# A change to a kernel

A Trainium2 kernel in raw Bass. Each change is traced through the code before it is run; then its result is given, and at the end why.

## The kernel

This version passes the check below. Parts that the changes do not touch are left out, as marked.

~~~python
from contextlib import ExitStack, contextmanager
import numpy as np
import concourse.bass as bass
from concourse import mybir
F32 = mybir.dt.float32
BF16 = mybir.dt.bfloat16
I32 = mybir.dt.int32
I16 = mybir.dt.int16
ALU = mybir.AluOpType
ACT = mybir.ActivationFunctionType
AX = mybir.AxisListType
P = 128
D = 64
DE = 16
T = 4
GE = T * P
SLOTS = 4
ATT = 2 * D + DE
# ... lines 19 to 21 left out
PAD = 2 * GE
# ... lines 23 to 28 left out
def at_least(eng, sem, value):
    if not isinstance(value, int) or value > 0:
        eng.wait_ge(sem, value)
def steps(eng, n, body, unroll=SLOTS, end=0, fill=None, filled=0):
    rounds = n // unroll
# ... lines 34 to 41 left out
    if loop_fill > 1:
        with eng.Fori(1, loop_fill) as r:
            one(r, True)
    if loop_fill < rounds - end:
        with eng.Fori(loop_fill, rounds - end) as r:
            one(r, False)
    for r in range(rounds - end, rounds):
        one(r, fill is not None and r < filled)
def before(g, k, r, by=1):
    return (g - by, (k - by) % SLOTS, r if k >= by else r - 1)
def after(g, k, r):
    return (g + 1, (k + 1) % SLOTS, r if k < SLOTS - 1 else r + 1)
def stage(f, lag, n, g, k, r, unroll=SLOTS):
    if not isinstance(g, int) or 0 <= g - lag < n:
        f(g - lag, (k - lag) % unroll, r + (k - lag) // unroll)
def pipeline(eng, n, body, late, unroll=SLOTS, fill=None, filled=0):
    steps(eng, n, body, unroll, end=1, fill=fill, filled=filled)
    for g in range(n, n + late):
        body(g, g % unroll, g // unroll)
def one_ahead(eng, n, *stages):
    def body(*at):
        for f, lag in stages:
            stage(f, lag, n, *at, unroll=2)
    for f, lag in stages:
# ... lines 66 to 71 stand in the diff
    eng.nop(nofuse=True)
def bcast(ap, axis, n):
    a = ap.unsqueeze(axis)
    shape = list(a.shape)
    shape[axis] = n
    return a.broadcast_to(shape)
ROWS = {}
for _name, _n in (("att", D), ("bias", D), ("gamma", D), ("beta", D), ("b2_l1", D), ("w_att2", ATT), ("b_att2", 1),
                  ("ln_g", 2 * D), ("ln_b", 2 * D), ("b2_l3", D), ("eps", 1)):
    ROWS[_name] = slice(ROWS["_end"] if ROWS else 0, (ROWS["_end"] if ROWS else 0) + _n)
    ROWS["_end"] = ROWS[_name].stop
def program(nc, x, src, dst, ea16, ea64, rowvec, wtab0, w_e, wtab1, w2, wtab2, watt_e, wgru, bgru, w1, w3, out):
    N, E = x.shape[0], src.shape[0]
    NBLK = -(-N // P)
    NB = NBLK + NBLK % 2
    assert E % (P * SORT_T) == 0 and NB < P and D == x.shape[1]
    NG = (E + NBLK * (GE - 1)) // GE
    NG = -(-NG // AHEAD) * AHEAD
    EPP = E // P
    last_rows = N - P * (NBLK - 1)
    with ExitStack() as top:
        def dram(name, shape, dt=F32):
            return nc.dram_tensor(name, shape, dt).ap()
        def sb_in(ctx, name, shape, dt=F32):
            return ctx.enter_context(nc.sbuf_tensor(name, shape, dt))
        def ps_in(ctx, name, shape, dt=F32):
            return ctx.enter_context(nc.psum_tensor(name, shape, dt))
        held = []
        def sem_in(ctx, name):
            held.append(nc.alloc_semaphore(name))
            return held[-1]
# ... lines 103 to 113 left out
        key16 = dram("key16", (E + PAD,), I16)
        lastp = dram("lastp", (E + PAD,), I32)
        startp = dram("startp", (E + PAD,))
        eap = dram("eap", (E + PAD, DE))
# ... lines 118 to 123 left out
        ident = sb("ident", [P, P])
        iota_n = sb("iota_n", [P, P])
        ones = sb("ones", [P, P])
        identb = sb("identb", [P, P], BF16)
        iota_b = sb("iota_b", [P, P], BF16)
        pcol = sb("pcol", [P, 1])
        X = sb("X", [P, NB, D])
# ... lines 131 to 135 left out
        PTW = (NB + 1) * 3 * ATT
        raw = sb("PT", [P, PTW], BF16)
        KEPT = 4 * EPP
        assert (NB + 1) * 3 * D + 2 * SORT_T * REC * 2 <= PTW - KEPT and NB * 2 * D * 2 <= PTW - KEPT
        def lent(at, n, dt):
            per = 1 if dt is F32 or dt is I32 else 2
            return raw[:, 2 * at:2 * at + 2 * n // per].bitcast(dt)
        posf = lent((PTW - KEPT) // 2, EPP, F32)
        kk = raw[:, PTW - 2 * EPP:PTW].bitcast(I16).rearrange("p (c j) -> p c j", j=2)
# ... lines 145 to 154 left out
        with phase() as ctx:
# ... lines 156 to 160 left out
            s_id, s_x, s_fill, s_dma, s_ones, s_cast = (sem_in(ctx, n) for n in (
# ... lines 162 to 164 left out
            def _(pool):
                pool.memset(ident[:], 0.0).then_inc(s_id, 1)
                pool.wait_ge(s_id, 1)
                pool.affine_select(out=ident[:], in_=ident[:], compare_op=ALU.not_equal, fill=1.0, base=0,
                                   pattern=[[-1, P]], channel_multiplier=1).then_inc(s_id, 1)
                pool.iota(ii[:], [[1, P]], base=0, channel_multiplier=0).then_inc(s_id, 1)
                pool.iota(pi[:], [[0, 1]], base=0, channel_multiplier=1).then_inc(s_id, 1)
            @block.vector
            def _(dve):
                dve.memset(X[:], 0.0).then_inc(s_x, 1)
                dve.memset(z16[:], 0.0).then_inc(s_fill, 1)
                dve.memset(fk[:, 0:8], FAR).then_inc(s_fill, 1)
                dve.memset(fk[:, 8:16], 0).then_inc(s_fill, 1)
                dve.memset(fk16[:], FAR16).then_inc(s_fill, 1)
                dve.memset(ones[:], 1.0).then_inc(s_ones, 1)
                dve.wait_ge(s_id, 4)
                dve.tensor_copy(pcol[:], pi[:]).then_inc(s_cast, 1)
                dve.tensor_copy(iota_n[:], ii[:]).then_inc(s_cast, 1)
                dve.tensor_copy(iota_b[:], ii[:]).then_inc(s_cast, 1)
                dve.tensor_copy(identb[:], ident[:]).then_inc(s_cast, 1)
            @block.sync
            def _(sp):
                sp.dma_start(rows[:], rowvec.partition_broadcast(P)).then_inc(s_dma, 16)
                sp.wait_ge(s_x, 1)
                sp.dma_start(X[:, 0:NBLK - 1, :], x[0:P * (NBLK - 1), :].rearrange("(b p) d -> p b d", p=P)).then_inc(s_dma, 16)
# ... lines 190 to 196 stand in the diff
                sp.dma_start(srcp[E:E + PAD].rearrange("(p c) -> p c", p=P), fk[:, 8:16]).then_inc(s_dma, 16)
                sp.dma_start(eap[E:E + PAD, :].rearrange("(p c) d -> p (c d)", p=P), z16[:]).then_inc(s_dma, 16)
# ... lines 199 to 214 stand in the diff
            jd = sb_in(ctx, "jd", [P, P])
            giota_i = sb_in(ctx, "giota_i", [P, NG], I32)
            giota = sb_in(ctx, "giota", [P, NG])
# ... lines 218 to 236 stand in the diff
            s_rz, s_rm, s_rec = (sem_in(ctx, n) for n in ("record_zeroed", "record_marked", "records_set"))
            n_rec = -(-NG * T // RUN)
            with nc.Block() as block:
                @block.sync
                def _(sp):
                    sp.dma_start(keys[0], dst.rearrange("(p c) -> p c", p=P)).then_inc(s_k, 16)
                    sp.dma_start(keys[1], src.rearrange("(p c) -> p c", p=P)).then_inc(s_k, 16)
# ... lines 244 to 308 stand in the diff
                        do(dve.tensor_copy(gf, gi[:, o, :]))
                        do(dve.tensor_tensor_scan(gend, gf, gf, 0.0, ALU.add, ALU.bypass))
                        do(dve.scalar_tensor_tensor(pad, gf, float(GE), c, ALU.mult, ALU.subtract))
                        do(dve.tensor_tensor(at, gend, gf, ALU.subtract))
                        do(dve.tensor_scalar(at, at, float(GE), None, ALU.mult))
                        do(dve.tensor_tensor_reduce(jd[:], gend, ident[:], 1.0, 0.0, ALU.mult, ALU.add, cols[:, o, 0:1]))
                        do(dve.tensor_tensor_reduce(jd[:], pad, ident[:], 1.0, 0.0, ALU.mult, ALU.add, cols[:, o, 1:2]))
                        do(dve.tensor_scalar(past[:, o, :], giota[:], cols[:, o, 0:1], None, ALU.is_ge))
                    dve.memset(jd[:], 1.0).then_inc(s_past, 1)
                    nt = 0
                    for o in range(2):
                        for c in range(NSL):
                            a, b = 512 * c, min(NG, 512 * c + 512)
                            nt += 1
                            dve.wait_ge(s_psg, nt)
                            at_least(dve, s_tab, nt - 1)
                            do(dve.tensor_scalar(fo[:, a:b], ps_g[:, nt % 2, 0:b - a], float(NB), None, ALU.min))
                            if o == 0:
                                do(dve.tensor_scalar(base_node[:, 0, a:b], fo[:, a:b], float(P), None, ALU.mult))
                            dve.tensor_copy(blk[:, o, a:b], fo[:, a:b]).then_inc(s_tab, 1)
                    dve.wait_ge(s_tab, 2 * NSL)
                    for c in range(NSL):
                        a, b = 512 * c, min(NG, 512 * c + 512)
                        nt += 1
                        dve.wait_ge(s_psg, nt)
# ... lines 334 to 364 stand in the diff
                        for c in range(NSL):
                            a, b = 512 * c, min(NG, 512 * c + 512)
                            nt += 1
# ... lines 368 to 373 stand in the diff
            lent = SLOTS * T * sum(width for _, width in buffers) <= NB * D
            for name, width in buffers:
                size = SLOTS * T * width
                views.append(H[:].rearrange("p b d -> p (b d)")[:, used:used + size].rearrange("p (k t c) -> p k t c", k=SLOTS, t=T)
                             if lent else sb_in(ctx, name, [P, SLOTS, T, width]))
                used += size
            return views
        def chain(eng, sem):
            n = 0
            def do(ins):
                nonlocal n
                n += 1
                ins.then_inc(sem, 1)
                eng.wait_ge(sem, n)
            return do
        def layer_input(layer):
            with phase() as ctx:
                st = sb_in(ctx, f"ln_stat{layer}", [P, 4, NB])
                epsc = sb_in(ctx, f"ln_eps{layer}", [P, 1])
                s_v, s_var, s_std = (sem_in(ctx, f"{n}{layer}") for n in ("ln_steps", "ln_var_ready", "ln_std_ready"))
                sq = room[:, 0:NB, 0:D]
                with nc.Block() as block:
                    @block.vector
                    def _(dve):
# ... lines 398 to 403 left out
                        dve.tensor_reduce(st[:, 1, :], sq, AX.X, ALU.add).then_inc(s_var, 1)
# ... lines 405 to 414 left out
        def node_tables(layer, weights, width, n_gather, table, fold=False):
            n_pt = width - n_gather
            PT = PT2 if layer == 2 else PT1
            with phase() as ctx:
# ... lines 419 to 425 left out
                s_w, s_one, s_fold, s_hb, s_t, s_hT, s_mm, s_st, s_p0, s_r, s_p1, s_pt = (sem_in(ctx, f"{n}{layer}") for n in (
                    "weights_landed", "ones_row", "weights_folded", "block_copied", "block_turned", "turned_copied", "rows_ready", "rows_staged",
                    "first_part", "first_rest", "second_part", "rows_kept"))
                s_out = [sem_in(ctx, f"rows_stored{layer}_{k}") for k in range(2)]
                with nc.Block() as block:
# ... lines 431 to 433 left out
                        def body(b, k, r):
                            sp.wait_ge(s_st, b + 1)
                            settle(sp)
                            sp.dma_start(table[bass.ds(b * P, P), :], staged[:, k, :]).then_inc(s_out[k], 16)
# ... lines 438 to 441 left out
                    def _(dve):
                        dve.memset(hT[D:D + 1, :, :], 1.0).then_inc(s_one, 1)
                        if fold:
                            dve.wait_ge(s_w, 16)
                            dve.tensor_tensor(w[0:D, D:2 * D], w[0:D, D:2 * D], w[0:D, 0:D], ALU.subtract).then_inc(s_fold, 1)
# ... lines 447 to 449 left out
                        def keep(b, k, r):
# ... lines 451 to 456 left out
                            dve.tensor_tensor(rest[:], ps_w[:, k, n_gather:width], part[0], ALU.subtract).then_inc(s_r, 1)
# ... lines 458 to 461 left out
                            dve.tensor_tensor(part[2], rest[:], part[1], ALU.subtract).then_inc(s_pt, 1)
                        one_ahead(dve, NB, (copy, -1), (keep, 0))
                    @block.tensor
                    def _(pe):
# ... lines 466 to 468 left out
                        def body(b, k, r):
                            pe.wait_ge(s_hb, b + 1)
                            at_least(pe, s_hT, b - 1)
                            settle(pe)
                            pe.transpose(ps_t[0:D, k, 0:P], hb[:, k, :], ident[:]).then_inc(s_t, 1)
                            pe.wait_ge(s_hT, b + 1)
                            at_least(pe, s_st, b - 1)
                            at_least(pe, s_pt, b - 1)
                            pe.matmul(ps_w[:, k, 0:width], hT[:, k, :], w[:], start=True, stop=True).then_inc(s_mm, 1)
# ... lines 478 to 480 left out
                        def body(b, k, r):
                            act.wait_ge(s_t, b + 1)
                            at_least(act, s_mm, b - 1)
                            act.copy(hT[0:D, k, :], ps_t[0:D, k, 0:P]).then_inc(s_hT, 1)
                            act.wait_ge(s_mm, b + 1)
                            at_least(act, s_out[k], r * 16)
                            act.copy(staged[:, k, :], ps_w[:, k, 0:n_gather]).then_inc(s_st, 1)
                        steps(act, NB, body, 2)
        def attention(layer, order, table, heads, width, we, n_val):
            R = table.shape[1]
            PT = PT2 if layer == 2 else PT1
            VC = n_val // heads + 1
# ... lines 493 to 496 left out
            with phase() as ctx:
                def sbl(name, shape, dt=F32):
                    return sb_in(ctx, f"{name}{layer}", shape, dt)
                def seml(name):
                    return sem_in(ctx, f"{name}{layer}")
# ... lines 502 to 529 left out
                sel = sbl("sel", [2 * heads, heads, P], BF16)
                junk = sbl("junk", [P, 2, T, P], BF16)
# ... lines 532 to 538 left out
                V = sbl("V", [P, T, heads, VC])
# ... lines 540 to 557 left out
                s_lb = [seml(f"scores_spread{h}_") for h in range(heads)]
# ... lines 559 to 563 left out
                with nc.Block() as block:
                    @block.sync
                    def _(sp):
# ... lines 567 to 569 left out
                        def body(g, k, r):
# ... lines 571 to 575 left out
                            if layer == 0:
# ... lines 577 to 579 left out
                                sp.dma_start(ea[:, k], eap[bass.ds(e, GE), :].rearrange("(p t) c -> p t c", p=P)).then_inc(s_ld[k], 16)
# ... lines 581 to 609 left out
                    def _(dve):
# ... lines 611 to 619 left out
                        def onehot(g, k, r):
# ... lines 621 to 624 left out
                            for t in range(T):
                                ins = dve.tensor_scalar(ohb[:, q, t, :], iota_b[:], lo[:, t:t + 1], None, ALU.is_equal)
# ... lines 627 to 632 left out
                        def scores(g, k, r):
# ... lines 634 to 643 left out
                            else:
# ... lines 645 to 647 left out
                                for b in range(banks):
                                    ts = slice(b * tpb, (b + 1) * tpb)
                                    ins = dve.tensor_tensor(z[:, ts, :], zv[b], G[:, k, ts, 0:width], ALU.add)
# ... lines 651 to 736 left out
                    def _(pe):
                        pe.wait_ge(s_w, 16 * T)
                        pe.wait_ge(s_sel, 1)
                        def turn(g, k, r):
# ... lines 741 to 743 left out
                            for t in range(T):
                                mm = pe.transpose(ps_oh[:, t, :], ohb[:, q, t, :], identb[:])
# ... lines 746 to 752 left out
                            mm = pe.transpose(ps_ea[0:T * DE, 0:P], ea[:, k], ident[:])
                            mm.then_inc(s_eaP, 1)
                        def turn_scores(g, k, r):
                            pe.wait_ge(s_lp, g + 1)
                            at_least(pe, s_lTc, g)
                            for t in range(T):
                                mm = pe.transpose(ps_lT[0:2 * heads, t * P:(t + 1) * P], lgp[:, t].rearrange("p a h -> p (a h)"), identb[:])
# ... lines 760 to 774 left out
                        def key_rows(g, k, r):
                            blk_g = pe.value_load(blk[0:1, order, bass.ds(g, 1)], min_val=0, max_val=NB)
                            pe.wait_ge(s_ohN, g + 1)
                            for t in range(T):
                                for i in range(3):
                                    mm = pe.matmul(zv[t // tpb][:, t % tpb, :], ohN[:, k, t, :], PT[:, bass.ds(blk_g, 1), i, 0:width].rearrange("p a c -> p (a c)"),
                                                   start=False, stop=(i == 2 and t % tpb == tpb - 1))
                            mm.then_inc(s_z, 1)
                        def edge_maxima(g, k, r):
# ... lines 784 to 786 left out
                            for t in range(T):
                                for i in range(2):
                                    mm = pe.matmul(ps_m[:, t * heads:(t + 1) * heads], ohN[:, k, t, :], mnp[:, i], start=(i == 0), stop=(i == 1))
                            mm.then_inc(s_me, 1)
                        def node_sums(g, k, r):
# ... lines 792 to 794 left out
                            for t in range(T):
                                mm = pe.matmul(ps_a[:, 0:heads * VC], oh[:, k, t, :], V[:, t].rearrange("p h c -> p (h c)"),
# ... lines 797 to 802 left out
                        def body(*at):
                            stage(spread_first, 1, NG, *at)
                            stage(node_sums, 2, NG, *at)
                            stage(feature_rows, -1, NG, *at)
                            stage(turn_scores, 0, NG, *at)
                            stage(spread_others, 1, NG, *at)
                            stage(key_rows, -1, NG, *at)
                            stage(edge_maxima, 1, NG, *at)
                            stage(turn, -2, NG, *at)
# ... lines 812 to 816 left out
                    def _(act):
# ... lines 818 to 831 left out
                        def kept(g, k, r):
                            act.wait_ge(s_g[k], (r + 1) * (16 * T))
                            at_least(act, s_V, g - SLOTS + 1)
                            settle(act)
                            act.copy(Gv[:, k], G[:, k]).then_inc(s_kept, 1)
# ... lines 837 to 877 left out
        def source_attention():
            U = AHEAD
            R, width, v0 = ATT + D, ATT, ATT
            VC = D + 1
            PT = PT2
            att = rows[:, ROWS["w_att2"]]
            tpb = T // 2
            with phase() as ctx:
# ... lines 886 to 901 left out
                hi = sbl("hi", [P, T], BF16)
                junk = sbl("junk", [P, GE], BF16)
# ... lines 904 to 929 left out
                with nc.Block() as block:
# ... lines 931 to 952 left out
                        def body(*at):
                            stage(edges, 0, NG, *at, unroll=U)
                            stage(keys_out, 1, NG, *at, unroll=U)
                            stage(keys_in, 2, NG, *at, unroll=U)
# ... lines 957 to 960 left out
                        def body(g, k, r):
                            pool.wait_ge(s_ld[k], (r + 1) * 16)
                            at_least(pool, s_acc, g - SLOTS + 1)
                            settle(pool)
                            for t in range(T):
                                pool.indirect_dma_start(G[:, k % SLOTS, t, 0:R], None, tab2,
                                                        bass.IndirectOffsetOnAxis(ap=rs[:, k, t, 1:2], axis=0)).then_inc(s_g[k % SLOTS], 16)
                        steps(pool, NG, body, unroll=U)
                    @block.vector
                    def _(dve):
# ... lines 971 to 980 left out
                        def scores(g, k, r):
# ... lines 982 to 985 left out
                            for b in range(2):
                                ts = slice(b * tpb, (b + 1) * tpb)
                                ins = dve.tensor_tensor(z[:, ts, :], zv[b], G[:, k % SLOTS, ts, 0:width], ALU.add)
# ... lines 989 to 1098 left out
                        def body(*at):
                            stage(feature_rows, -1, NG, *at, unroll=U)
                            stage(turn, -2, NG, *at, unroll=U)
                            stage(spread, 0, NG, *at, unroll=U)
                            stage(key_rows, -1, NG, *at, unroll=U)
                            stage(edge_maxima, 0, NG, *at, unroll=U)
                            stage(node_sums, 1, NG, *at, unroll=U)
# ... lines 1106 to 1145 left out
                        def body(*at):
                            stage(high_part, 0, NG, *at, unroll=U)
                            stage(turned, -2, NG, *at, unroll=U)
                            stage(local_keys, -5, NG, *at, unroll=U)
                            stage(features, -5, NG, *at, unroll=U)
                            stage(penalty, -1, NG, *at, unroll=U)
                            stage(rescale, 0, NG, *at, unroll=U)
                            stage(weights, 0, NG, *at, unroll=U)
# ... lines 1154 to 1203 left out
        def segment_max():
            with phase() as ctx:
# ... lines 1206 to 1216 left out
                S = sb_in(ctx, "m_S", [D, 2, GE])
# ... lines 1218 to 1231 left out
                PT = PT1
# ... lines 1233 to 1252 left out
                        def body(g, k, r):
                            stage(edges, 0, NG, g, k, r)
                            stage(resets, 1, NG, g, k, r)
# ... lines 1256 to 1258 left out
                        def body(g, k, r):
                            at_least(pool, s_z, g - SLOTS + 1)
                            pool.wait_ge(s_ld[k], (r + 1) * (16 * N_LOADS))
                            settle(pool)
                            for t in range(T):
                                pool.indirect_dma_start(G[:, k, t, :], None, tab1,
                                                        bass.IndirectOffsetOnAxis(ap=idx[:, k, t, :], axis=0)).then_inc(s_g[k], 16)
# ... lines 1266 to 1304 left out
                        def body(*at):
                            stage(add, 0, NG, *at)
                            stage(onehots, -2, NG, *at)
                            stage(scan, 1, NG, *at)
                            stage(last_edges, 0, NG, *at)
                            stage(keep, 2, NG, *at)
# ... lines 1311 to 1352 left out
                        def body(*at):
                            stage(turn_hidden, 1, NG, *at)
                            stage(turn_scanned, 2, NG, *at)
                            stage(key_rows, 0, NG, *at)
                            stage(messages, 1, NG, *at)
                            stage(values, 2, NG, *at)
# ... lines 1359 to 1374 left out
                        def body(*at):
                            stage(hidden_turned, 1, NG, *at)
                            stage(scanned, 2, NG, *at)
                            stage(relu, 0, NG, *at)
                        filler.first(act)
                        pipeline(act, NG, body, 2, fill=lambda k, r: filler.keys(act, k, r), filled=filler.rounds - 1)
        def segment_sum():
            with phase() as ctx:
                rs = sb_in(ctx, "g_rs", [P, SLOTS, T, REC], I32)
                ea = rs[:].bitcast(F32)[:, :, :, EA64:EA64 + D]
                G = sb_in(ctx, "g_G", [P, SLOTS, T, D])
# ... lines 1386 to 1398 left out
                        def body(g, k, r):
                            at_least(sp, s_e, g - SLOTS + 1)
                            at_least(sp, s_lo, g - SLOTS + 1)
                            settle(sp)
                            at_least(sp, s_g[k], r * (16 * T))
                            settle(sp)
                            sp.dma_start(rs[:, k], rec[bass.ds(g * GE, GE), :].rearrange("(p t) c -> p t c", p=P)).then_inc(s_ld[k], 16)
# ... lines 1406 to 1408 left out
                        def body(g, k, r):
                            at_least(pool, s_z, g - SLOTS + 1)
                            pool.wait_ge(s_ld[k], (r + 1) * 16)
                            settle(pool)
                            for t in range(T):
                                pool.indirect_dma_start(G[:, k, t, :], None, tab3,
                                                        bass.IndirectOffsetOnAxis(ap=rs[:, k, t, 1:2], axis=0)).then_inc(s_g[k], 16)
# ... lines 1416 to 1438 left out
                        def body(g, k, r):
                            group(g, k, r)
                            if not (isinstance(g, int) and g == 0):
                                keep(g - 1, (k - 1) % SLOTS, r if k else r - 1)
# ... lines 1443 to 1455 left out
                        def body(*at):
                            stage(features, -1, NG, *at)
                            stage(relu, 0, NG, *at)
# ... lines 1459 to 1462 left out
                        def body(g, k, r):
                            q = k % 2
                            pe.wait_ge(s_oh, g + 1)
                            pe.wait_ge(s_zr, g + 1)
                            at_least(pe, s_done, g - 1)
                            for t in range(T):
                                mm = pe.matmul(ps_a[:, q, 0:D], oh[:, q, t, :], zr[:, q, t, :], start=(t == 0), stop=(t == T - 1))
                            mm.then_inc(s_acc, 1)
# ... lines 1471 to 1605 left out
                        def body(b, k, r):
                            pe.wait_ge(s_cp, b * 2 + 2)
                            at_least(pe, s_hmT, b - 1)
                            pe.transpose(ps_t[:, k, 0:P], hm[:, k, :], ident[:]).then_inc(s_t, 1)
                            pe.wait_ge(s_hmT, b + 1)
                            at_least(pe, s_pre, b - 1)
                            pe.matmul(ps_w[:, k, 0:4 * D], hmT[:, k], w[:], start=True, stop=False)
                            pe.matmul(ps_w[:, k, 0:4 * D], ones[0:2, :], bias[:], start=False, stop=True).then_inc(s_mm, 1)
# ... lines 1614 to 1807 left out
~~~

## The check

Each version is built for the chip and then run in the instruction-level simulator with its race detector on. The run must end, and the outputs must be finite and agree with the reference within bounds. A version can fail by a data race, a semaphore race, a deadlock, NaN or inf, wrong values, a read of memory that it has not written, or a refusal by the build. The simulator fills memory that was never written with NaN and refuses most reads of bytes that still belong to an earlier tile. The race detector takes semaphore waits and drains, with what follows from them, as order. Queue order serves between TensorE's matmuls and transposes, except in the row-tile case below; on another engine it does not order a compute instruction's write after an earlier compute instruction's read, whatever the distance. It also counts as data races, when nothing orders them, two engines on one PSUM bank and 32-partition quadrant, reads included; two matmuls from different row tiles of one tiling mode into one bank and quadrant; and two Pool instructions in which different Q7 cores both read or both write the same 16 partitions, the cores being counted from each operand's start partition. A wait on an engine's compute instruction covers its earlier compute instructions. Most reads of SBUF or PSUM bytes last written under another tensor's name are refused, padding included.

## Change 1, to the kernel above

~~~diff
--- before.py
+++ after.py
@@ -66,6 +66,16 @@
         if lag < 0:
             f(0, 0, 0)
     pipeline(eng, n, body, max(0, *(lag for _, lag in stages)), unroll=2)
+def by_two(eng, n, body):
+    rounds = n // 2
+    for j in range(min(2, n)):
+        body(j, j % 2)
+    if rounds > 2:
+        with eng.Fori(1, rounds - 1) as i:
+            for u in range(2):
+                body(i * 2 + u, u)
+    for j in range(max(2, 2 * (rounds - 1)), n):
+        body(j, j % 2)
 def is_group(g, n):
     return isinstance(g, int) and g == n
 def settle(eng):
@@ -190,7 +200,6 @@
                 sp.dma_start(X[0:last_rows, NBLK - 1, :], x[P * (NBLK - 1):N, :]).then_inc(s_dma, 16)
                 sp.dma_start(keyp[1:1 + E].rearrange("(a b) -> a b", a=16), dst.rearrange("(a b) -> a b", a=16)).then_inc(s_dma, 16)
                 sp.dma_start(srcp[0:E].rearrange("(a b) -> a b", a=16), src.rearrange("(a b) -> a b", a=16)).then_inc(s_dma, 16)
-                sp.dma_start(eap[0:E, :].rearrange("(a b) d -> a (b d)", a=64), ea16.rearrange("(a b) d -> a (b d)", a=64)).then_inc(s_dma, 16)
                 sp.wait_ge(s_fill, 4)
                 sp.dma_start(keyp[1 + E:1 + E + PAD].rearrange("(p c) -> p c", p=P), fk[:, 0:8]).then_inc(s_dma, 16)
                 sp.dma_start(keyp[0:1].rearrange("(p c) -> p c", p=1), fk[0:1, 0:1]).then_inc(s_dma, 16)
@@ -199,16 +208,40 @@
                 sp.dma_start(lastp[E:E + PAD].rearrange("(p c) -> p c", p=P), fk[:, 0:8]).then_inc(s_dma, 16)
                 sp.dma_start(startp[E:E + PAD].rearrange("(p c) -> p c", p=P), fk[:, 8:16].bitcast(F32)).then_inc(s_dma, 16)
                 sp.dma_start(key16[E:E + PAD].rearrange("(p c) -> p c", p=P), fk16[:]).then_inc(s_dma, 16)
-                sp.wait_ge(s_dma, 16 * 13)
+                sp.wait_ge(s_dma, 16 * 12)
         with phase() as ctx:
+            BR = P // 3
+            NR = -(-NBLK // BR)
+            K3 = 3 * BR
+            per = [min(BR, NBLK - BR * i) for i in range(NR)]
+            assert EPP <= 3584 and NR <= 3
+            chunks = [(a, min(EPP, a + 512)) for a in range(0, EPP, 512)]
+            cut = -(-len(chunks) // 2)
+            halves = [h for h in (chunks[:cut], chunks[cut:]) if h]
             keys = [lent(o * EPP, EPP, I32) for o in range(2)]
             ki = lent(2 * EPP, EPP, I32)
-            hi = [raw[:, (6 + o) * EPP:(7 + o) * EPP] for o in range(2)]
-            mask = sb_in(ctx, "mask", [P, EPP], I16)
-            junk = mask[:].bitcast(BF16)
-            tri = sb_in(ctx, "tri", [P, P])
-            first = sb_in(ctx, "first", [P, P])
-            cnt = sb_in(ctx, "cnt", [P, 2, P])
+            below = [lent(o * EPP, EPP, F32) for o in range(NR)]
+            hi = raw[:, 6 * EPP:7 * EPP]
+            mask = sb_in(ctx, "mask", [P, 2, EPP], BF16)
+            dig = [raw[:, (7 + i) * EPP:(8 + i) * EPP] for i in range(2)] + [sb_in(ctx, "dig2", [P, EPP], BF16)[:]]
+            assert 9 * EPP <= PTW - KEPT
+            key16s = mask[:, 0].bitcast(I16)
+            prevk = posf.bitcast(I32)
+            nextk = raw[:, PTW - 2 * EPP:PTW].bitcast(I32)
+            piece = prevk
+            band = sb_in(ctx, "band", [P, 2 * K3], BF16)
+            sel_f = sb_in(ctx, "sel_f", [P, BR])
+            sel = sb_in(ctx, "sel", [P, BR], BF16)
+            pick = sb_in(ctx, "pick", [P, BR])
+            own = sb_in(ctx, "own", [P, BR])
+            sub_f = sb_in(ctx, "sub_f", [P, P])
+            sub = sb_in(ctx, "sub", [P, P], BF16)
+            digit = sb_in(ctx, "digit", [P, 1], I32)
+            shift = sb_in(ctx, "shift", [P, 2])
+            bound = sb_in(ctx, "bound", [P, 4])
+            chunk = sb_in(ctx, "chunk", [P, 1], I32)
+            firstk = sb_in(ctx, "firstk", [P, 1])
+            begin = sb_in(ctx, "begin", [P, NR])
             small = [sb_in(ctx, f"small{o}", [P, 6, P]) for o in range(2)]
             gi = sb_in(ctx, "gi", [P, 2, P], I32)
             cols = sb_in(ctx, "cols", [P, 2, 2])
@@ -218,19 +251,18 @@
             past = sb_in(ctx, "past", [P, 2, NG])
             fo = sb_in(ctx, "fo", [P, NG])
             ps_all = ps_in(ctx, "ps_all", [P, 3584])
-            assert EPP <= 3584
-            ps_scan = ps_all[:, 0:EPP]
             ps_c = ps_all[:, 0:2 * P].rearrange("p (o b) -> p o b", o=2)
             ps_g = ps_all[:, 512:1536].rearrange("p (k c) -> p k c", k=2)
             ps_f = ps_in(ctx, "ps_f", [P, 512])
-            s_k, s_gi, s_hi, s_cnt, s_ct, s_sm, s_past, s_psg, s_tab = (sem_in(ctx, n) for n in (
-                "keys_landed", "group_iota", "hi_steps", "counted", "counts_summed", "table_steps", "past_ready",
-                "group_sums", "group_sums_read"))
-            prevk = posf.bitcast(I32)
-            nextk = raw[:, PTW - 2 * EPP:PTW].bitcast(I32)
-            s_nb, s_dv, s_rows = (sem_in(ctx, n) for n in ("neighbours_landed", "derived", "derived_stored"))
-            s_tri, s_before, s_kk, s_first, s_mask, s_scan, s_place = (sem_in(ctx, n) for n in (
-                "tri_ready", "earlier_partitions", "keys_kept", "first_places", "block_mask", "block_ranks", "places"))
+            s_k, s_nb, s_gi, s_sel, s_pre, s_dv, s_rows, s_kk = (sem_in(ctx, n) for n in (
+                "keys_landed", "neighbours_landed", "group_iota", "selectors", "prepared", "derived", "derived_stored", "keys_kept"))
+            s_fr, s_chunk, s_piece, s_lb, s_ct = (sem_in(ctx, n) for n in (
+                "first_keys_spread", "chunk_found", "chunk_gathered", "bounds_found", "counts_spread"))
+            s_m1, s_sum, s_tot, s_sm, s_past, s_psg, s_tab = (sem_in(ctx, n) for n in (
+                "block_mask", "column_sums", "prefix_sums", "table_steps", "past_ready", "group_sums", "group_sums_read"))
+            s_dig, s_m2, s_place = (sem_in(ctx, n) for n in ("digits", "place_mask", "places_kept"))
+            s_rank = [sem_in(ctx, f"places_{h}") for h in range(len(halves))]
+            s_eap = sem_in(ctx, "features_copied")
             NSL = -(-NG // 512)
             RUN = min(80, NB * D // REC)
             rinit = H[:].rearrange("p b d -> p (b d)")[:, 0:RUN * REC].bitcast(I32).rearrange("p (r c) -> p r c", c=REC)
@@ -244,65 +276,109 @@
                     sp.dma_start(prevk, keyp[0:E].rearrange("(p c) -> p c", p=P)).then_inc(s_nb, 16)
                     sp.dma_start(nextk, keyp[2:2 + E].rearrange("(p c) -> p c", p=P)).then_inc(s_nb, 16)
                     sp.wait_ge(s_dv, 5)
+                    sp.dma_start(lastp[0:E].rearrange("(p c) -> p c", p=P), nextk).then_inc(s_rows, 16)
                     sp.dma_start(startp[0:E].rearrange("(p c) -> p c", p=P), posf).then_inc(s_rows, 16)
-                    sp.dma_start(lastp[0:E].rearrange("(p c) -> p c", p=P), nextk).then_inc(s_rows, 16)
-                    sp.dma_start(key16[0:E].rearrange("(p c) -> p c", p=P), mask[:]).then_inc(s_rows, 16)
+                    sp.dma_start(key16[0:E].rearrange("(p c) -> p c", p=P), key16s).then_inc(s_rows, 16)
+                    sp.wait_ge(s_rows, 48)
+                    sp.dma_start(eap[0:E, :].rearrange("(a b) d -> a (b d)", a=64), ea16.rearrange("(a b) d -> a (b d)", a=64)).then_inc(s_eap, 16)
                     sp.wait_ge(s_rm, 1)
                     places = rec.rearrange("(p r) c -> p r c", p=P)
                     for r in range(0, NG * T, RUN):
                         m = min(RUN, NG * T - r)
                         sp.dma_start(places[:, r:r + m, :], rinit[:, 0:m, :]).then_inc(s_rec, 16)
                     sp.wait_ge(s_rec, 16 * n_rec)
+                    sp.wait_ge(s_eap, 16)
                 @block.gpsimd
                 def _(pool):
                     pool.iota(giota_i[:], [[1, NG]], base=0, channel_multiplier=0).then_inc(s_gi, 1)
+                    def chosen(tile, j, step, base, value, n):
+                        pool.affine_select(out=tile[:], in_=tile[:], compare_op=ALU.not_equal, fill=value, base=base,
+                                           pattern=[[step, j]], channel_multiplier=1).then_inc(s_sel, 1)
+                        pool.wait_ge(s_sel, n)
+                    pool.memset(sel_f[:], 0.0).then_inc(s_sel, 1)
+                    pool.memset(own[:], 0.0).then_inc(s_sel, 1)
+                    pool.memset(pick[:], 0.0).then_inc(s_sel, 1)
+                    pool.memset(sub_f[:], -1.0).then_inc(s_sel, 1)
+                    pool.wait_ge(s_sel, 4)
+                    top_row = 3 * (BR - 1)
+                    for d in range(3):
+                        chosen(sel_f, BR, 3, -top_row - d, float(256 ** d), 5 + 2 * d)
+                        chosen(own, BR, 3, -top_row - d, 1.0, 6 + 2 * d)
+                    chosen(pick, BR, 3, -top_row, 1.0, 11)
+                    pool.affine_select(out=sub_f[:], in_=sub_f[:], compare_op=ALU.is_ge, fill=0.0, base=0,
+                                       pattern=[[-1, P]], channel_multiplier=1).then_inc(s_sel, 1)
                     pool.memset(rinit, 0).then_inc(s_rz, 1)
                     pool.wait_ge(s_rz, 1)
                     pool.memset(rinit[:, :, 0:1], -1).then_inc(s_rm, 1)
-                    pool.affine_select(out=tri[:], in_=ones[:], compare_op=ALU.is_gt, fill=0.0, base=0,
-                                       pattern=[[1, P]], channel_multiplier=-1).then_inc(s_tri, 1)
+                    pool.wait_ge(s_chunk, 1)
+                    pool.wait_ge(s_rows, 48)
+                    pool.indirect_dma_start(piece, None, dst.rearrange("(p c) -> p c", p=P),
+                                            bass.IndirectOffsetOnAxis(ap=chunk[:], axis=0)).then_inc(s_piece, 16)
+                    pool.wait_ge(s_piece, 16)
                 @block.vector
                 def _(dve):
-                    nh = 0
-                    dve.wait_ge(s_gi, 1)
-                    dve.tensor_copy(giota[:], giota_i[:]).then_inc(s_hi, 1)
-                    dve.memset(cnt[:], 0.0).then_inc(s_hi, 1)
+                    def chain_on(sem):
+                        n = 0
+                        def do(ins):
+                            nonlocal n
+                            n += 1
+                            ins.then_inc(sem, 1)
+                            dve.wait_ge(sem, n)
+                        return do
+                    pre = chain_on(s_pre)
                     dve.wait_ge(s_k, 32)
                     dve.wait_ge(s_nb, 32)
                     dve.tensor_tensor(posf, prevk, keys[0], ALU.not_equal).then_inc(s_dv, 1)
                     dve.tensor_tensor(nextk.bitcast(F32), nextk, keys[0], ALU.is_equal).then_inc(s_dv, 1)
-                    dve.tensor_copy(mask[:], keys[0]).then_inc(s_dv, 1)
+                    dve.tensor_copy(key16s, keys[0]).then_inc(s_dv, 1)
                     dve.wait_ge(s_dv, 3)
                     dve.tensor_scalar(posf, posf, -3.0e38, None, ALU.mult).then_inc(s_dv, 1)
                     dve.scalar_tensor_tensor(nextk, nextk.bitcast(F32), float(FAR), keys[0], ALU.mult, ALU.add).then_inc(s_dv, 1)
-                    nh = 2
-                    for o in range(2):
-                        dve.wait_ge(s_hi, nh)
-                        dve.tensor_scalar(ki, keys[o], 7, None, ALU.arith_shift_right).then_inc(s_hi, 1)
-                        dve.wait_ge(s_hi, nh + 1)
-                        dve.tensor_copy(hi[o], ki).then_inc(s_hi, 1)
-                        nh += 2
-                    dve.wait_ge(s_hi, nh)
+                    pre(dve.tensor_copy(firstk[:], keys[0][:, 0:1]))
+                    pre(dve.tensor_scalar(ki, keys[1], 7, None, ALU.arith_shift_right))
+                    pre(dve.tensor_copy(hi, ki))
+                    pre(dve.tensor_scalar(keys[1], keys[1], P - 1, None, ALU.bitwise_and))
+                    pre(dve.tensor_scalar(bound[:, 0:1], pcol[:], float(P), None, ALU.mult))
+                    dve.wait_ge(s_fr, 1)
+                    pre(dve.tensor_scalar(jd[:], ps_f[:, 0:P], bound[:, 0:1], None, ALU.is_lt, ALU.add, accum_out=bound[:, 1:2]))
+                    pre(dve.tensor_scalar(bound[:, 1:2], bound[:, 1:2], -1.0, 0.0, ALU.add, ALU.max))
+                    dve.tensor_copy(chunk[:], bound[:, 1:2]).then_inc(s_chunk, 1)
+                    pre(dve.memset(band[:], 0.0))
+                    pre(dve.memset(band[:, K3 - 3:K3], 1.0))
+                    dve.wait_ge(s_gi, 1)
+                    pre(dve.tensor_copy(giota[:], giota_i[:]))
+                    dve.wait_ge(s_sel, 12)
+                    pre(dve.tensor_copy(sel[:], sel_f[:]))
+                    pre(dve.tensor_copy(sub[:], sub_f[:]))
+                    pre(dve.tensor_reduce(bound[:, 2:3], sel_f[:], AX.X, ALU.max))
+                    pre(dve.tensor_scalar(shift[:, 0:1], bound[:, 2:3], 256.0, 8.0, ALU.is_ge, ALU.mult))
+                    pre(dve.tensor_scalar(shift[:, 1:2], bound[:, 2:3], 65536.0, 8.0, ALU.is_ge, ALU.mult))
+                    pre(dve.tensor_tensor(digit[:, 0:1], shift[:, 0:1], shift[:, 1:2], ALU.add))
                     dve.wait_ge(s_rows, 48)
-                    for o in range(2):
-                        def count(b):
-                            dve.tensor_scalar(junk, hi[o], iota_n[:, bass.ds(b, 1)], None, ALU.is_equal, ALU.add,
-                                              accum_out=cnt[:, o, bass.ds(b, 1)]).then_inc(s_cnt, 1)
-                        at_least(dve, s_cnt, o * NBLK)
-                        count(0)
-                        with dve.Fori(1, NBLK) as b:
-                            dve.wait_ge(s_cnt, b + o * NBLK)
-                            count(b)
-                    ns = 0
+                    dve.tensor_copy(kk[:, :, 0], keys[1]).then_inc(s_kk, 1)
+                    dve.tensor_copy(kk[:, :, 1], keys[0]).then_inc(s_kk, 1)
+                    dve.wait_ge(s_kk, 2)
+                    for i in range(NR):
+                        def block_mask(j, u):
+                            at_least(dve, s_sum, j + (BR * i - 1))
+                            dve.tensor_scalar(mask[:, u], hi, iota_n[:, bass.ds(j + BR * i, 1)], None, ALU.is_equal).then_inc(s_m1, 1)
+                        by_two(dve, per[i], block_mask)
+                        dve.wait_ge(s_sum, BR * i + per[i])
+                        dve.tensor_tensor_scan(below[i][0:K3], ps_all[0:K3, 0:EPP], mask[0:K3, 0], 0.0, ALU.add, ALU.bypass).then_inc(s_tot, 1)
+                    do = chain_on(s_sm)
+                    dve.wait_ge(s_piece, 16)
+                    do(dve.tensor_scalar(mask[:, 0], piece, bound[:, 0:1], None, ALU.is_lt, ALU.add, accum_out=bound[:, 3:4]))
+                    dve.scalar_tensor_tensor(bound[:, 3:4], bound[:, 1:2], float(EPP), bound[:, 3:4], ALU.mult, ALU.add).then_inc(s_lb, 1)
                     dve.wait_ge(s_ct, 1)
-                    def do(ins):
-                        nonlocal ns
-                        ns += 1
-                        ins.then_inc(s_sm, 1)
-                        dve.wait_ge(s_sm, ns)
                     for o in range(2):
                         c, gf, gend, pad, padsum, at = (small[o][:, k, :] for k in range(6))
-                        do(dve.tensor_copy(c, ps_c[:, o, :]))
+                        if o == 0:
+                            do(dve.tensor_copy(gf, ps_c[:, 0, :]))
+                            do(dve.memset(c, 0.0))
+                            do(dve.tensor_tensor(c[:, 0:P - 1], gf[:, 1:P], gf[:, 0:P - 1], ALU.subtract))
+                        else:
+                            do(dve.memset(c, 0.0))
+                            do(dve.tensor_copy(c[:, 0:NBLK], ps_c[:, 1, 0:NBLK]))
                         do(dve.tensor_scalar(gf, c, float(GE - 1), None, ALU.add))
                         do(dve.tensor_copy(gi[:, o, :], gf))
                         do(dve.tensor_scalar(gi[:, o, :], gi[:, o, :], 9, None, ALU.arith_shift_right))
@@ -334,31 +410,57 @@
                         do(dve.scalar_tensor_tensor(fo[:, a:b], giota[:, a:b], float(GE), ps_g[:, nt % 2, 0:b - a], ALU.mult, ALU.subtract))
                         do(dve.tensor_scalar(fo[:, a:b], fo[:, a:b], float(E), None, ALU.min))
                         dve.tensor_copy(goff[:, a:b], fo[:, a:b]).then_inc(s_tab, 1)
-                    do(dve.tensor_scalar(keys[1], keys[1], P - 1, None, ALU.bitwise_and))
-                    dve.tensor_copy(kk[:, :, 0], keys[1]).then_inc(s_kk, 1)
-                    dve.tensor_copy(kk[:, :, 1], keys[0]).then_inc(s_kk, 1)
-                    dve.wait_ge(s_before, 1)
-                    dve.wait_ge(s_tab, 3 * NSL)
-                    dve.scalar_tensor_tensor(first[:], small[1][:, 5, :], 1.0, ps_f[:, 0:P], ALU.subtract, ALU.add).then_inc(s_first, 1)
-                    dve.memset(posf, 0.0).then_inc(s_first, 1)
-                    dve.wait_ge(s_first, 2)
-                    def rank(b):
-                        dve.tensor_scalar(mask[:], hi[1], iota_n[:, bass.ds(b, 1)], None, ALU.is_equal).then_inc(s_mask, 1)
-                        dve.wait_ge(s_mask, b + 1)
-                        dve.tensor_tensor_scan(ps_scan, mask[:], mask[:], first[:, bass.ds(b, 1)], ALU.add, ALU.bypass).then_inc(s_scan, 1)
-                        dve.wait_ge(s_scan, b + 1)
-                        settle(dve)
-                        dve.copy_predicated(posf, mask[:], ps_scan).then_inc(s_place, 1)
-                    rank(0)
-                    with dve.Fori(1, NBLK) as b:
-                        dve.wait_ge(s_place, b)
-                        rank(b)
+                    at = small[1][:, 5, :]
+                    for i in range(NR):
+                        n = per[i]
+                        do(dve.tensor_tensor_reduce(jd[0:K3, 0:n], at[0:K3, BR * i:BR * i + n], own[0:K3, 0:n], 1.0, 0.0, ALU.mult, ALU.add,
+                                                    begin[0:K3, i:i + 1]))
+                        whole = below[i].bitcast(I32)
+                        do(dve.tensor_scalar(whole[0:K3], below[i][0:K3], begin[0:K3, i:i + 1], None, ALU.add))
+                        do(dve.tensor_tensor(whole[0:K3], whole[0:K3], digit[0:K3, 0:1].broadcast_to([K3, EPP]), ALU.arith_shift_right))
+                        do(dve.tensor_scalar(whole[0:K3], whole[0:K3], 255, None, ALU.bitwise_and))
+                        dve.tensor_copy(dig[i][0:K3], whole[0:K3]).then_inc(s_dig, 1)
+                    do(dve.memset(posf, 0.0))
+                    n_h = len(halves)
+                    for i in range(NR):
+                        def place(j, u):
+                            b = j + BR * i
+                            at_least(dve, s_rank[-1], b - 1)
+                            at_least(dve, s_place, (b - 1) * n_h)
+                            dve.tensor_scalar(mask[:, u], hi, iota_n[:, bass.ds(b, 1)], None, ALU.is_equal).then_inc(s_m2, 1)
+                        def kept(j, u):
+                            b = j + BR * i
+                            for h, cs in enumerate(halves):
+                                x, y = cs[0][0], cs[-1][1]
+                                dve.wait_ge(s_rank[h], b + 1)
+                                settle(dve)
+                                dve.copy_predicated(posf[:, x:y], mask[:, u, x:y].bitcast(I16), ps_all[:, x:y]).then_inc(s_place, 1)
+                        def both(j, u):
+                            if not isinstance(j, int) or j + 1 < per[i]:
+                                place(j + 1, 1 - u)
+                            kept(j, u)
+                        place(0, 0)
+                        by_two(dve, per[i], both)
                 @block.tensor
                 def _(pe):
-                    pe.wait_ge(s_cnt, 2 * NBLK)
-                    pe.matmul(ps_all[:, 0:2 * P], ones[:], cnt[:].rearrange("p o b -> p (o b)"), start=True, stop=True).then_inc(s_ct, 1)
-                    pe.wait_ge(s_tri, 1)
-                    pe.matmul(ps_f[:, 0:P], tri[:], cnt[:, 1, :], start=True, stop=True).then_inc(s_before, 1)
+                    pe.wait_ge(s_pre, 1)
+                    pe.matmul(ps_f[:, 0:P], firstk[:].broadcast_to([P, P]), ident[:], start=True, stop=True).then_inc(s_fr, 1)
+                    for i in range(NR):
+                        def column_sums(j, u):
+                            pe.wait_ge(s_m1, j + (BR * i + 1))
+                            if isinstance(j, int) and j == 0:
+                                at_least(pe, s_tot, i)
+                            for a, b in chunks:
+                                mm = pe.matmul(ps_all[0:K3, a:b], band[:, bass.ds(j * 3, K3)], mask[:, u, a:b],
+                                               start=isinstance(j, int) and j == 0, stop=isinstance(j, int) and j == per[i] - 1)
+                            mm.then_inc(s_sum, 1)
+                        by_two(pe, per[i], column_sums)
+                    pe.wait_ge(s_tot, NR)
+                    for i in range(NR):
+                        pe.matmul(ps_c[:, 1, BR * i:BR * i + per[i]], below[i][0:K3, EPP - 1:EPP].broadcast_to([K3, P]), pick[0:K3, 0:per[i]],
+                                  start=True, stop=True)
+                    pe.wait_ge(s_lb, 1)
+                    pe.matmul(ps_c[:, 0, :], bound[:, 3:4].broadcast_to([P, P]), ident[:], start=True, stop=True).then_inc(s_ct, 1)
                     pe.wait_ge(s_past, 1)
                     nt = 0
                     for o, w in ((0, None), (1, None), (0, 1)):
@@ -368,6 +470,19 @@
                             at_least(pe, s_tab, nt - 2)
                             lhs = ones[:] if w is None else cols[:, 0, 1:2].broadcast_to([P, P])
                             pe.matmul(ps_g[:, nt % 2, 0:b - a], lhs, past[:, o, a:b], start=True, stop=True).then_inc(s_psg, 1)
+                    pe.wait_ge(s_tab, 3 * NSL)
+                    pe.wait_ge(s_dig, NR)
+                    for i in range(NR):
+                        def places(j, u):
+                            b = j + BR * i
+                            pe.wait_ge(s_m2, b + 1)
+                            for h, cs in enumerate(halves):
+                                at_least(pe, s_place, b * len(halves) - (len(halves) - 1 - h))
+                                for x, y in cs:
+                                    pe.matmul(ps_all[:, x:y], sub[:], mask[:, u, x:y], start=True, stop=False)
+                                    mm = pe.matmul(ps_all[:, x:y], sel[0:K3, bass.ds(j, 1)].broadcast_to([K3, P]), dig[i][0:K3, x:y], start=False, stop=True)
+                                mm.then_inc(s_rank[h], 1)
+                        by_two(pe, per[i], places)
         ACC = sb("ACC", [P, NB + 1, HEADS * (D // HEADS + 1)])
         def in_place_of_h(ctx, *buffers):
             views, used = [], 0
~~~

### Trace

Step 1. Hunks in order.
- `by_two`: new loop helper, two peeled trips, a `Fori`, then a tail.
- First phase: the `eap` copy is removed and the `s_dma` total drops from 13 to 12 transfers.
- Sort setup: `keys`, `ki`, `below`, `hi`, `dig`, `key16s`, `prevk`, `nextk` and `piece` are views over `raw`, `mask` or `posf`; `mask` becomes `[P, 2, EPP]` BF16; selectors, `bound` and new semaphores appear.
- PSUM: `ps_all` (7 banks) and `ps_f` (1 bank) keep their sizes.
- sync: `eap` copy moves here under `s_eap`.
- gpsimd: selectors on `s_sel`, then an indirect gather into `piece`.
- vector: block masks, scans, lower bounds, digits, placement.
- tensor: key spread, column sums, totals, placement matmuls.

Step 2. `by_two`. For n=42, rounds=21: bodies 0 and 1, then i=1..19 gives 2..39, tail `range(40, 42)`. For n=37, rounds=18: loop 2..33, tail 34..36. For n=3 the tail is 2 alone. Every index runs once and u=j%2 holds throughout.

Step 3. The moved `eap` copy. The first phase had 13 counted transfers and loses one, matching `16 * 12`. The new copy waits for `s_rows` 48 and ends under `sp.wait_ge(s_eap, 16)` inside the block, so later phases find the data landed.

Step 4. Selector geometry. BR=42, K3=126. `band` has ones in columns 123..125, and slice `ds(j*3, 126)` puts them at rows 123-3j..125-3j. For j=0 these are rows 123..125; for j=41 rows 0..2, with the slice ending at 249 of 252. `chosen` has its equality at p=123-3j+d, the same rows. The `s_sel` count is 4 memsets, 5..10 in pairs, 11 for `pick`, 12 for `sub_f`; vector waits for 12. The values 1, 256, 65536 and digits 0..255 are exact in BF16. `digit` becomes 0, 8 or 16 by row.

Step 5. Is the arithmetic of places right? The scan gives an inclusive column prefix; adding `begin` and subtracting the mask rows at p>=m through `sub` leaves begin plus all earlier edges in column order. That is a permutation within each block. `firstk` spread over `ps_f` gives the last chunk whose first key is below 128p; counting in `piece` completes the lower bound. Partition 0 clamps to chunk 0 and count 0. Differences of the bounds give the dst counts, with the last entry left 0 by the memset.

Step 6. PSUM order. Each 512-column chunk is one bank. `column_sums` sets `start` at j=0 only, over rows 0..125, and later trips add. The second pass writes the banks only after `at_least(pe, s_tot, i)`. In placement, half 0 of block b waits for `s_place` 2b-1, which is half 0 of block b-1 copied, and half 1 waits for 2b. `copy_predicated` waits for `s_rank[h]` b+1. No bank is shared by two engines at once there.

Step 7. Reused SBUF in `raw`. `below[0]` covers `keys[0]`: its last readers include the `kk` copies, closed by `dve.wait_ge(s_kk, 2)`. `below[1]` covers `keys[1]`, closed by the same line. `piece` overwrites `posf` after `pool.wait_ge(s_rows, 48)`, so the store of start flags has read it. `hi` sits at 6..7 EPP and `dig` at 7..9 EPP, apart from the rest.

Step 8. Mask slots against TensorE. `block_mask` for b waits for `s_sum` at b-1, which means column sums of b-2 are complete, the last TensorE reader of that slot. b=2 waits for 1; b=41 waits for 40. With BR even, parity carries across passes. In `place`, b waits for `s_rank[-1]` b-1 and `s_place` (b-1)*n_h, covering both the matmul and the predicated copy of b-2.

Step 9. Does anything else read a mask slot? The scan does:
`dve.tensor_tensor_scan(below[i][0:K3], ps_all[0:K3, 0:EPP], mask[0:K3, 0], 0.0, ALU.add, ALU.bypass).then_inc(s_tot, 1)`.
Slot 0 is its second tensor input. Bypass leaves its value unused, yet it is an operand the instruction streams. Who waits for `s_tot` before slot 0 is written again?

If NR is 2 or more, the next vector instruction is `block_mask(0, 0)` with b=42. Its wait is `at_least(dve, s_sum, 41)`, already met before the scan, because the scan followed `dve.wait_ge(s_sum, 42)`. It writes `mask[:, 0]`. TensorE's wait on `s_tot` is in `column_sums(0)`, and vector sees a result of that only at b=44, through `s_sum` 43. Too late for b=42.

Step 10. N is not printed, so NR may be 1; is the last scan covered? After it come `dve.wait_ge(s_piece, 16)` and
`do(dve.tensor_scalar(mask[:, 0], piece, bound[:, 0:1], None, ALU.is_lt, ALU.add, accum_out=bound[:, 3:4]))`,
which writes `mask[:, 0]`. The `s_piece` increment depends on `s_chunk` and `s_rows`, both raised before any scan. `do` waits only after its own instruction. No wait on `s_tot` exists on vector. The first wait that would imply the scan is `s_ct`, behind this write.

Step 11. Does queue order save it? The check says vector queue order does not order a write after an earlier read. The Trainium skill's VectorE page describes a pipeline flush after each operation but says it is not a visibility fence; it grants no order the detector would count. Both pairs overlap in partitions 0..125 of slot 0. The scan therefore has an unordered overwrite for every NR.

Step 12. Remaining places. Vector reads `below[i]` again only after `s_ct`, which follows `pe.wait_ge(s_tot, NR)`. TensorE reads `pick` after vector's `s_sel` wait, through `s_tot`. `posf` is cleared under `do` before the predicated copies, and successive copies are chained by `s_rank` and `s_place`. The `ps_c` columns past NBLK are not read at o=1. The gather offsets stay within 0..127. Nothing else opens.

Step 13. Weighing. Values, PSUM banks, counts and progress all trace through. The fault is the dummy operand `mask[0:K3, 0]` of the scan, overwritten by the next vector instruction with only stale or unrelated waits between. It is present on every schedule. The doubt left is whether the detector counts a bypassed input as read; the forecast is a data race on `mask`.

Verdict before the run: it fails with a data race (chance of passing: 23 in 100).

### Result

The version failed with a data race.

~~~text
RaceCondition: Single-core race (core 0)
WRITE(mask) without proper synchronization with prior op READ(mask) which is DVE instruction #77, but this WRITE is only synchronized with DVE instructions through #76.
Prior Instruction I-307 : DVE TensorScalarPtr wait:S[column_sums]>=42 out=[dt.float32@PT_set:[[21384, 126], [1, 3125]]] in=[dt.float32@ps_all_set:[[3584, 126], [1, 3125]], 0, dt.bfloat16@mask_set:[[6250, 126], [1, 3125]]] op0=AluOpType.add reverse0=False op1=AluOpType.bypass reverse1=False apply_transpose=False is_tensor_scalar_addr=False is_scalar_tensor_tensor=True is_tensor_tensor_scan=True negate_second_output=False  update:S[prefix_sums]++1
Current Instruction I-309 : DVE TensorScalarPtr wait:S[column_sums]>=41 out=[dt.bfloat16@mask_set:[[6250, 128], [1, 3125]]] in=[dt.bfloat16@PT_set+18750:[[42768, 128], [1, 3125]], dt.float32@iota_n_set+42:[[128, 128], [1, 1]]] op0=AluOpType.is_equal reverse0=False op1=AluOpType.bypass reverse1=False apply_transpose=False is_tensor_scalar_addr=False is_scalar_tensor_tensor=False is_tensor_tensor_scan=False negate_second_output=False  update:S[block_mask]++1
~~~

## Trying a fix

Steps 9 to 11 found it. I-307, DVE #77, is the pass 0 scan reading slot 0 of `mask`; I-309 is `block_mask(0, 0)` of pass 1, `iota_n` column 42, rewriting that slot after `column_sums` 41 only, hence ordered through #76. Waiting for each scan's `s_tot` also covers Step 10's later write.

~~~diff
--- before.py
+++ after.py
@@ -366,4 +366,5 @@
                         dve.wait_ge(s_sum, BR * i + per[i])
                         dve.tensor_tensor_scan(below[i][0:K3], ps_all[0:K3, 0:EPP], mask[0:K3, 0], 0.0, ALU.add, ALU.bypass).then_inc(s_tot, 1)
+                        dve.wait_ge(s_tot, i + 1)
                     do = chain_on(s_sm)
                     dve.wait_ge(s_piece, 16)
~~~

The scan of pass i raises `s_tot` to i + 1, so the wait ends once that scan has finished and needs nothing from another engine. Both later writes of slot 0, the next pass and the count in `piece`, then follow it. No count or space changes. Placement traces as ordered through `s_rank` and `s_place`, and the digits stay within 24 bits. The remaining risk is a later fault that the early stop hid, in the gather, the placement or a left-out consumer. Chance of passing: 84 in 100.

The patched version passed the check.

The run confirms that one `dve.wait_ge(s_tot, i + 1)` after each scan clears the reported race and that no later fault was hidden behind it; the patched version was not run on a chip. It cures the fault with a completion wait on the scan. One reason given before that run needs correcting: `column_sums` 41 alone orders I-309 only through the block mask before #76. The order through #76 comes from the wait for `column_sums` 42 that stands before the scan.

## Why change 1 failed

The deciding rule is the check's: on VectorE, queue order does not order a write after an earlier read. A wait that TensorE's work satisfied before the scan was issued cannot supply that order. Before the change, `dve.wait_ge(s_scan, b + 1)` stood behind each scan in `rank`, so the next write of the mask came after the scan.

On a chip harm looks unlikely: op1 is bypass, so the mask operand's value should not enter the sum, and column sums had finished with slot 0. The VectorE page grants no such order, saying an instruction that is not held starts earlier; the harmlessness rests on the bypassed operand and was not run.

The trace in hindsight. The forecast was right. Step 9 decided it, with the exact pair of the message. Step 10 is false in "The first wait that would imply the scan is `s_ct`": the `s_sm` wait inside the first `do` covers earlier vector instructions, hence the scan; it too stands behind the write, so the hazard remains. Step 1 is false in calling all of `dig` views, and step 7 in placing all of it at 7..9 EPP: `dig[2]` is a tensor of its own, `dig2`, which changes nothing about the race. The result settles step 13's doubt: a bypassed tensor input counts as read. Step 10 left NR open; the message's PT row of 42768 gives NB + 1 = 99, so NR = 3. The second pair of step 10 was not reported, since the run stopped at the first; the same added wait orders it in the patched version.

To carry over. When a scan or other vector instruction gets a dummy tensor operand from a rotating buffer, treat it as a real read. Before the slot's next write, even on the same engine, find a wait or drain that implies that the instruction has completed; a wait on a later compute instruction of that engine serves too. A wait that only covers the slot's TensorE readers does not.
